# A change to a kernel

A Trainium2 kernel in raw Bass. Each change is traced through the code before it is run; then its result is given, and at the end why.

## The inputs

The reference program's inputs, by name, type and shape:

~~~text
r_user_rep: float32 [512, 512]
r_indices: int32 [512, 50]
L0_rec_item_embeddings: float32 [12500, 512]
L0_rec_W_fuse: float32 [1024, 512]
L0_rec_b_fuse: float32 [512]
L0_rec_W_proj: float32 [512, 12500]
L0_rec_b_proj: float32 [12500]
~~~

## The kernel

This version passes the check below. Parts that the changes do not touch are left out, as marked.

~~~python
from contextlib import ExitStack
import concourse.bass as bass
from concourse import mybir
P = 128
F32 = mybir.dt.float32
F32R = mybir.dt.float32r
I32 = mybir.dt.int32
ALU = mybir.AluOpType
ACT = mybir.ActivationFunctionType
AX_X = mybir.AxisListType.X
TILES = 4
HK = 4
CHUNK = 500
RESIDENT = 8
ROUNDS = 8
UNITS = 7
SLOTS = (11, 11, 17, 17)
LISTING = 2
LISTED = 7
SORTED = 24
RING = 9
USES = tuple(n + (t < LISTING) for t, n in enumerate(SLOTS))
START = tuple(sum(USES[:t]) for t in range(TILES))
HOME_AT = (2, 2, 2, 2)
LAPS_AT = (8, 8, 7, 7)
DVE_FIRST = 7
PE_FIRST = SLOTS[0] - DVE_FIRST
PE_LAST = 0
AHEAD = 5
TURN_EVERY = RESIDENT + 1
HOME_AFTER = (0, 7, 6, 6)
FAR = 1024.0
OUT_SLOTS = 3
BIAS_SLOTS = 8
LO_ROW = 32
def retrieval_scores(nc, user_t_in, indices, table, w_fuse, b_fuse, last_item, w_proj, b_proj, out):
    H, B = user_t_in.shape
    K = indices.shape[1] // TILES
    V = table.shape[0]
    CHUNKS = V // CHUNK
    LAST = V - 1
    COLUMNS = SORTED + K
    assert B == TILES * P and H == HK * P and V % CHUNK == 0 and CHUNKS == RESIDENT + 1 + 2 * ROUNDS
    assert max(SLOTS) + 2 < SORTED < K and AHEAD + 2 * (RESIDENT - 2) == SLOTS[-1] and SLOTS[0] + 2 + LISTED <= SORTED
    user_dram = user_t_in.rearrange("(k p) n -> k p n", p=P)
    wf_dram = w_fuse.rearrange("(s k p) n -> s p k n", s=2, p=P)
    bp_dram = b_proj.rearrange("(a v) -> a v", a=1)
    out_dram = out.rearrange("(t p) v -> t p v", p=P)
    out_pairs = out.rearrange("(q s p) v -> s p q v", q=2, s=2, p=P)
    with ExitStack() as ctx:
        def sb(name, shape, dt=F32):
            return ctx.enter_context(nc.sbuf_tensor(name, shape, dt))
        def sem(name):
            return ctx.enter_context(nc.semaphore(name))
        w_hi = sb("w_hi", [P, 2 * UNITS, 2, CHUNK], F32R)
        w_lo = sb("w_lo", [P, 2 * UNITS, 2, CHUNK], F32R)
        w_raw = sb("w_raw", [P, 2, HK, CHUNK])
        f_hi = sb("f_hi", [P, TILES, HK, P], F32R)
# ... lines 59 to 66 left out
        out_sb = sb("out_sb", [P, OUT_SLOTS, CHUNK])
# ... lines 68 to 82 left out
        listing = sb("listing", [P, LISTING, LISTED, 2])
        list_row = sb("list_row", [P, LISTING], I32)
        list_token = sb("list_token", [P, LISTING])
# ... lines 86 to 88 left out
        with ExitStack() as first:
            def fb(name, shape, dt=F32):
                return first.enter_context(nc.sbuf_tensor(name, shape, dt))
# ... lines 92 to 109 left out
        pair_bias = [[t[:, j, 0:CHUNK] for j in range(2)] for t in (
            s_sum[:, :, :].rearrange("p (a b) n -> p a (b n)", a=2), odd_bias)]
        pair_out = [part_out[:, 0, :, :], part_out[:, 1, :, :], out_sb[:, 0:2, :]]
        pairs_ps = [ctx.enter_context(nc.psum_tensor(f"pair{i}", [P, 2, 512], F32)) for i in range(4)]
        banks = [pairs_ps[i // 2][:, i % 2, :] for i in range(8)]
        idx = out_sb[:, 0, 0:TILES * K].bitcast(I32)
        key = out_sb[:, 0, TILES * K:2 * TILES * K]
        flags = out_sb[:, 1, 0:TILES * K]
        bias_rows = total[:, 0:CHUNK]
        bias_split = f_lo[:, TILES - 1, :, :].rearrange("p k n -> p (k n)")[:, 0:CHUNK]
        bias_pick = f_hi[:, TILES - 1, 0, 0:RESIDENT]
        kept = [ret_t[:, k, :] for k in range(HK)] + [out_sb[:, 2, j * P:(j + 1) * P] for j in range(2)]
        places = out_sb[:, 2, 2 * P:3 * P]
        scratch = part_out[:, :, :, :].rearrange("p a b n -> p (a b n)")
        spots = scratch[:, 0:LISTING * LISTED * P].rearrange("p (t j m) -> p t j m", t=LISTING, j=LISTED)
        later = scratch[:, (LISTING * LISTED) * P:(LISTING * LISTED + 1) * P]
        places_i = ring[:, RING - 1, 0:P].bitcast(I32)
        token = listing[:, 0, 0, 1:2]
        fused_ps = banks[0:HK]
        total_ps = banks[4]
        wide_ps = banks[5:8]
        first_ps = wide_ps[2]
        offset_ps = wide_ps[0][:, 0:2 * LISTING]
        list_ps = wide_ps[1][:, 0:2 * LISTING]
        single_ps = banks[0:TILES]
        b_ps, c_ps = pairs_ps[0], pairs_ps[1]
        a_ps = pairs_ps[2:4]
        first_idx_landed = sem("first_idx_landed")
        idx_landed = sem("idx_landed")
        user_landed = [sem(f"user_landed{k}") for k in range(HK)]
        wf_user_landed = [sem(f"wf_user_landed{k}") for k in range(HK)]
        wf_ret_landed = sem("wf_ret_landed")
        last_landed = sem("last_landed")
        bf_landed = sem("bf_landed")
        bias_rows_landed = sem("bias_rows_landed")
        bias_hi_ready = sem("bias_hi_ready")
        bias_lo_ready = sem("bias_lo_ready")
        w_landed = [[sem(f"w_landed{e}_{h}") for h in range(2)] for e in range(4)]
        bias_landed = [sem(f"bias_landed{s}") for s in range(BIAS_SLOTS)]
        out_stored = [sem(f"out_stored{s}") for s in range(OUT_SLOTS)]
# ... lines 150 to 155 left out
        spots_ready = sem("spots_ready")
        packed = sem("packed")
        listed = sem("listed")
        list_kept = sem("list_kept")
        padded = sem("padded")
        zeroed = sem("zeroed")
        total_zeroed = sem("total_zeroed")
        ident_ready = sem("ident_ready")
        dve_step = sem("dve_step")
# ... lines 165 to 210 left out
        def raw_of(c):
            return c % 4
        def raw_uses(c):
            return c // 4 + 1
        def chunk_unit(of, c, k):
            if c % RESIDENT == 0:
                return (w0_hi, w0_lo)[of][:, k:k + 2, :]
            return (w_hi, w_lo)[of][:, 2 * (c - 1) + k // 2, :, :]
        def chunk_rows(of, c, k):
            if c % RESIDENT == 0:
                return (w0_hi, w0_lo)[of][:, k, :]
            return (w_hi, w_lo)[of][:, 2 * (c - 1) + k // 2, k % 2, :]
        def pair_chunk(i, j):
            return RESIDENT + 1 + 2 * i + j
        def pair_raw(i, j):
            return (2 + j) if i % 2 else (1 - j)
        def b_block(i, k, j):
            return raws[pair_raw(i, j)][:, 2 * k:2 * k + 2, :]
        def unit(of, i, u):
            return (w_hi, w_lo)[of][:, UNITS * (i % 2) + u, :, :]
        B11, T2, B21, T3, T1, T4, B22 = range(UNITS)
        def unit_source(i, u):
            return {B11: b_block(i, 0, 0), B21: b_block(i, 1, 0), B22: b_block(i, 1, 1), T3: b_block(i, 0, 1),
                    T1: t_sums[:, 0, :, :], T2: t_sums[:, 1, :, :], T4: t_sums[:, 1, :, :]}[u]
        def units_made(i, u):
            return UNITS * i + u + 1
        def pair_loads(i):
            return i // 2 + 1
        def static(t):
            return SLOTS[t] + 1
        def place(t, i):
            return (START[t] + i) % RING
        def slot_uses(t, i):
            return (START[t] + i) // RING + 1
        def last_add(t):
            return SLOTS[t] - 1 - PE_LAST if t == 1 else SLOTS[t] - 1
        def adds_done(t, i):
            return (DVE_FIRST if t else 0) + sum(last_add(u) + 1 for u in range(1, t)) + i + 1
        def turn_bank(t):
            return wide_ps[(TURN_EVERY * t - 1) % 3] if t else first_ps
        def group_bank(t, c):
            return wide_ps[(TURN_EVERY * t + c) % 3]
        def group_of(t, c):
            return TILES * c + t if c >= RESIDENT else RESIDENT * t + c
        def wait_evacuated(engine, g):
            if g < RESIDENT:
                engine.wait_ge(first_evacuated, g + 1)
            else:
                engine.wait_ge(evacuated, g - RESIDENT + 1)
        block = ctx.enter_context(nc.Block())
        @block.sync
        def _(sp):
            def load_chunk(c):
                for h in range(2):
                    if c >= 4:
                        sp.wait_ge(lo_ready, 2 * (c - 4) + h + 1)
                    sp.dma_start(raws[raw_of(c)][:, 2 * h:2 * h + 2, :], w_proj[c, :, 2 * h:2 * h + 2, :])\
                      .then_inc(w_landed[raw_of(c)][h], 16)
            def load_bias(c):
                sp.dma_start(bias[:, c % BIAS_SLOTS:c % BIAS_SLOTS + 1, 0:CHUNK],
                             bp_dram[:, c * CHUNK:(c + 1) * CHUNK].unsqueeze(1).to_broadcast([P, 1, CHUNK]))\
                  .then_inc(bias_landed[c % BIAS_SLOTS], 16)
            def store(t, c):
                g = group_of(t, c)
                wait_evacuated(sp, g)
                sp.dma_start(out_dram[t, :, c * CHUNK:(c + 1) * CHUNK], out_sb[:, g % OUT_SLOTS, :])\
                  .then_inc(out_stored[g % OUT_SLOTS], 16)
            sp.dma_start(idx[:, 0:K], indices[:, 0:K]).then_inc(first_idx_landed, 16)
            for k in range(HK):
                sp.dma_start(wf_user[:, k, :], wf_dram[0, :, k, :]).then_inc(wf_user_landed[k], 16)
                if k == 0:
                    sp.dma_start(idx[:, K:TILES * K], indices[:, K:TILES * K]).then_inc(idx_landed, 16)
            sp.dma_start(last_rows[:], last_item.to_broadcast([P, H])).then_inc(last_landed, 16)
            load_chunk(0)
            sp.wait_ge(total_zeroed, 1)
# ... lines 286 to 301 left out
            def load_block(i, k, j):
                sp.dma_start(b_block(i, k, j), w_proj[pair_chunk(i, j), :, 2 * k:2 * k + 2, :])\
                  .then_inc(pair_landed[pair_raw(i, j)][k], 16)
            def load_pair(i):
                for j in range(2):
                    for k in range(2):
                        load_block(i, k, j)
            def load_pair_bias(i):
                for j in range(2):
                    c = pair_chunk(i, j)
                    sp.dma_start(pair_bias[i % 2][j].unsqueeze(1),
                                 bp_dram[:, c * CHUNK:(c + 1) * CHUNK].unsqueeze(1).to_broadcast([P, 1, CHUNK]))\
                      .then_inc(pair_bias_landed[i % 2][j], 16)
            def store_pair(i, n):
                e = 4 * i + n
                half, j = ((0, 0), (1, 1), (1, 0), (0, 1))[n]
                c = pair_chunk(i, j)
                sp.wait_ge(pair_evacuated, e + 1)
                sp.dma_start(out_pairs[half, :, :, c * CHUNK:(c + 1) * CHUNK], pair_out[e % OUT_SLOTS])\
                  .then_inc(pair_stored[e % OUT_SLOTS], 16)
# ... lines 322 to 373 left out
        def _(pool):
# ... lines 375 to 377 left out
            nc.gpsimd.iota(places_i, pattern=[[1, P]], base=1, channel_multiplier=0).then_inc(numbered, 1)
            nc.gpsimd.iota(list_row[:, 0:1], pattern=[[0, 1]], base=1, channel_multiplier=1).then_inc(numbered, 1)
            pool.wait_ge(zeroed, 1)
            nc.gpsimd.affine_select(out=ident[:], in_=ident[:], compare_op=ALU.not_equal, fill=1.0, base=0,
                                    pattern=[[-1, P]], channel_multiplier=1).then_inc(ident_ready, 1)
            def gather(to, column, **how):
                return nc.gpsimd.indirect_dma_start(
                    out=to, out_offset=None, in_=table,
                    in_offset=bass.IndirectOffsetOnAxis(ap=column, axis=0), **how)
            def place_free(t, i):
# ... lines 388 to 394 left out
                elif u == 0 and j >= DVE_FIRST:
                    pool.wait_ge(slot_summed, j - DVE_FIRST + 1)
                elif j > last_add(u):
                    pool.wait_ge(late_summed, j - last_add(u))
                else:
                    pool.wait_ge(added, adds_done(u, j))
            def gather_home(t):
                if t:
                    pool.wait_ge(home_added, t)
                gather(home[:], rows[:, t, 0:1]).then_inc(home_landed[t], 16)
            def more_laps(t):
                if t == 0:
                    pool.wait_ge(laps_ready, 1)
                pool.wait_ge(rest_ready, t + 1)
                laps = pool.value_load(laps_i[0:1, t:t + 1], min_val=2, max_val=COLUMNS - SLOTS[t])
                with pool.Fori(1, laps) as lap:
                    pool.wait_ge(lap_row_set[t], lap)
                    pool.wait_ge(home_landed[t], lap * 16)
                    pool.sem_inc(lap_ready, 1)
                    gather(home[:], lap_row[:, t:t + 1], compute_op=ALU.add).then_inc(home_landed[t], 16)
            for t in range(TILES):
                for i in range(USES[t]):
# ... lines 417 to 424 left out
                    if i == SLOTS[t]:
                        pool.wait_ge(listed, t + 1)
                    place_free(t, i)
                    skip = {} if t == 0 and i < RING else {"bounds_check": LAST - 1, "oob_is_err": False}
# ... lines 429 to 431 left out
        def _(act):
            for k in range(HK):
                act.dma_start(user_t[:, k, :], user_dram[k]).then_inc(user_landed[k], 16)
            def split_hi(c, halves=(0, 1)):
                for h in halves:
                    act.wait_ge(w_landed[raw_of(c)][h], 16 * raw_uses(c))
                    if c >= RESIDENT and h == 0:
                        act.wait_ge(projected, group_of(TILES - 1, c - RESIDENT) + 1)
                    nc.scalar.copy(chunk_unit(0, c, 2 * h), raws[raw_of(c)][:, 2 * h:2 * h + 2, :])\
                      .then_inc(hi_ready, 1)
            def keep(i):
                nc.scalar.activation(kept[i], ident[:], ACT.Copy, scale=mask[:, 0, DVE_FIRST + i + 1:DVE_FIRST + i + 2])\
                  .then_inc(kept_ready, 1)
            def mean(t):
                act.wait_ge(ret_turned, t + 1)
                if t:
                    act.wait_ge(fused, HK * t)
                for k in range(HK):
                    nc.scalar.mul(ret_t[:, k, :], turn_bank(t)[:, k * P:(k + 1) * P], 1.0 / K).then_inc(ret_ready, 1)
            def fused_hi(t, parts=range(HK)):
                for n in parts:
                    act.wait_ge(fused, HK * t + n + 1)
                    nc.scalar.activation(f_hi[:, t, n, :], fused_ps[n][:, t * P:(t + 1) * P], ACT.Identity,
                                         bias=bf_col[:, n:n + 1]).then_inc(f_hi_ready, 1)
            def keep_last(j):
                act.wait_ge(mask_ready, 2)
                act.wait_ge(fused, HK)
                nc.scalar.activation(ret_t[:, j, :], ident[:], ACT.Copy,
                                     scale=mask[:, 1, last_add(1) + j + 2:last_add(1) + j + 3]).then_inc(kept_ready, 1)
            def evacuate_first(c):
                act.wait_ge(projected, c + 1)
                if c >= OUT_SLOTS:
                    act.wait_ge(out_stored[c % OUT_SLOTS], 16 * (c // OUT_SLOTS))
                nc.scalar.copy(out_sb[:, c % OUT_SLOTS, :], group_bank(0, c)[:, 0:CHUNK]).then_inc(first_evacuated, 1)
            def store_first(c):
                act.wait_ge(first_evacuated, c + 1)
                act.dma_start(out_dram[0, :, c * CHUNK:(c + 1) * CHUNK], out_sb[:, c % OUT_SLOTS, :])\
                  .then_inc(out_stored[c % OUT_SLOTS], 16)
            act.wait_ge(ident_ready, 1)
            act.wait_ge(mask_ready, 1)
            for i in range(PE_FIRST):
                keep(i)
            nc.scalar.copy(bias_pick, ident[:, 0:RESIDENT]).then_inc(bias_hi_ready, 1)
            act.wait_ge(bias_hi_ready, 1)
            nc.scalar.copy(bias_pick[LO_ROW:LO_ROW + RESIDENT, :],
                           ident[LO_ROW:LO_ROW + RESIDENT, LO_ROW:LO_ROW + RESIDENT]).then_inc(bias_hi_ready, 1)
            act.wait_ge(bias_rows_landed, 32)
            nc.scalar.copy(bias_split, bias_rows).then_inc(bias_hi_ready, 1)
            act.wait_ge(packed, LISTING)
            split_hi(0)
            split_hi(1)
            mean(0)
            split_hi(2, (0,))
            act.wait_ge(bf_landed, 16)
            fused_hi(0)
            split_hi(2, (1,))
            split_hi(3)
            for c in range(RESIDENT):
                if c == RESIDENT - 1:
                    mean(1)
                evacuate_first(c)
# ... lines 493 to 495 left out
                if c < 2:
                    split_hi(4, (c,))
                elif c == 2:
                    split_hi(5)
                elif c < 5:
                    split_hi(6, (c - 3,))
                elif c < 7:
                    split_hi(7, (c - 5,))
            fused_hi(1)
# ... lines 505 to 507 left out
            def s_hi_of(q):
                act.wait_ge(s_summed, q + 1)
                nc.scalar.copy(s_hi[:, q, :, :, :].rearrange("p a k n -> p (a k n)"),
                               s_sum[:, :, :].rearrange("p a n -> p (a n)")).then_inc(s_hi_ready, 1)
            def unit_hi_of(i, u):
# ... lines 513 to 520 left out
                elif i == 1:
                    act.wait_ge(projected, group_of(TILES - 1, 1 + (UNITS + u) // 2) + 1)
                elif u in (B21,):
                    act.wait_ge(c_done, i - 1)
# ... lines 525 to 529 left out
            def keep_sum(i, n):
                act.wait_ge(a_done, 4 * i + n + 1)
                if n == 1 and i:
                    act.wait_ge(pair_evacuated, 4 * (i - 1) + 4)
                elif n == 2:
                    act.wait_ge(pair_evacuated, 4 * i + 1)
                elif n == 0 and i:
                    act.wait_ge(pair_evacuated, 4 * (i - 1) + 2)
                nc.scalar.copy(kept_sums[n % 2], a_ps[i % 2][:, :, 0:CHUNK]).then_inc(sum_kept, 1)
            def seed_b(i):
                act.wait_ge(pair_bias_landed[i % 2][1], 16 * (i // 2 + 1))
                if i:
                    act.wait_ge(pair_evacuated, 4 * (i - 1) + 4)
                else:
                    act.wait_ge(evacuated, TILES * RESIDENT - RESIDENT + 2)
                nc.scalar.copy(b_ps[:, :, 0:CHUNK], pair_bias[i % 2][1].unsqueeze(1).to_broadcast([P, 2, CHUNK]))\
                  .then_inc(b_seeded, 1)
            def seed_c(i):
                act.wait_ge(pair_bias_landed[i % 2][0], 16 * (i // 2 + 1))
                if i:
                    act.wait_ge(pair_evacuated, 4 * (i - 1) + 1)
                else:
                    act.wait_ge(evacuated, TILES * RESIDENT - RESIDENT + 4)
                nc.scalar.copy(c_ps[:, :, 0:CHUNK], pair_bias[i % 2][0].unsqueeze(1).to_broadcast([P, 2, CHUNK]))\
                  .then_inc(c_seeded, 1)
# ... lines 555 to 588 left out
        def _(dve):
            steps = [0]
            def then(instruction):
                steps[0] += 1
                instruction.then_inc(dve_step, 1)
                dve.wait_ge(dve_step, steps[0])
            def keys(a, b):
                here, raw = key[:, a:b], idx[:, a:b]
                then(nc.vector.tensor_scalar(here, raw, 0.0, float(V), ALU.is_lt, ALU.mult))
                then(nc.vector.scalar_tensor_tensor(here, raw, float(LAST), here, ALU.min, ALU.add))
                then(nc.vector.tensor_scalar(here, here, 0.0, -1.0, ALU.max, ALU.mult))
            def number():
                dve.wait_ge(numbered, 1)
                then(nc.vector.tensor_copy(places, places_i))
                dve.wait_ge(numbered, 2)
                then(nc.vector.tensor_copy(listing[:, :, :, 1].rearrange("p t j -> p (t j)"),
                                           list_row[:, 0:1].to_broadcast([P, LISTING * LISTED])))
                nc.vector.tensor_scalar(ones[:], token, 0.0, None, ALU.is_gt).then_inc(places_ready, 1)
                nc.vector.tensor_scalar(later, places, token, None, ALU.is_gt).then_inc(places_ready, 1)
            def key_of(t):
                return key[:, t * K:(t + 1) * K] if t < LISTING else rows[:, t, SORTED:COLUMNS].bitcast(F32)
            def sort(t):
                src = key_of(t)
                for n in range(SORTED // 8):
                    top = key_sorted[:, 8 * n:8 * n + 8]
                    then(nc.vector.max(top, src))
                    if t == 0:
                        nc.vector.tensor_scalar(rows[:, t, 8 * n:8 * n + 8], top, -1.0, None, ALU.mult)\
                          .then_inc(rows_ready, 1)
                    rest = key_left[:, n % 2, :]
                    then(nc.vector.match_replace(out=rest, in_to_replace=top, in_values=src, imm_value=-float(LAST)))
                    src = rest
                if t:
                    nc.vector.tensor_scalar(rows[:, t, 0:SORTED], key_sorted[:], -1.0, None, ALU.mult)\
                      .then_inc(rows_ready, 1)
                nc.vector.tensor_scalar(mask[:, t, :], key_sorted[:], -float(LAST), None, ALU.is_gt)\
                  .then_inc(mask_ready, 1)
                nc.vector.tensor_scalar(lap_row[:, t:t + 1], key_sorted[:, static(t):static(t) + 1], -1.0, None, ALU.mult)\
                  .then_inc(lap_row_set[t], 1)
                if t < LISTING:
                    then(nc.vector.tensor_scalar(listing[:, t, :, 0], key_sorted[:, static(t) + 1:static(t) + 1 + LISTED],
                                                 float(LAST), None, ALU.add))
                nc.vector.tensor_scalar(rows[:, t, SORTED:COLUMNS], src, -1.0, None, ALU.mult)\
                  .then_inc(rest_ready, 1)
                dve.wait_ge(mask_ready, t + 1)
                dve.wait_ge(rows_ready, SORTED // 8 + t)
                dve.wait_ge(rest_ready, t + 1)
            def count():
                then(nc.vector.tensor_scalar(flags, key[:], -float(LAST), None, ALU.is_gt))
                then(nc.vector.tensor_reduce(n_inner[:], flags.rearrange("p (t k) -> p t k", k=K), AX_X, ALU.add))
                nc.vector.tensor_scalar(extras[:], n_inner[:, 0:LISTING], -float(static(0) + 1), 0.0, ALU.add, ALU.max)\
                  .then_inc(counted, 1)
                then(nc.vector.tensor_copy(rows[:, LISTING:TILES, SORTED:COLUMNS].bitcast(F32),
                                           key[:, LISTING * K:TILES * K].rearrange("p (t k) -> p t k", k=K)))
            def count_columns():
                first, rest = most[:, 0:LISTING], most[:, LISTING:TILES]
                base = static(TILES - 1) + 1
                dve.wait_ge(counts_moved, 1)
                then(nc.vector.tensor_reduce(most[:], first_ps[:, :].rearrange("a (t p) -> a t p", p=P), AX_X, ALU.max))
                nc.vector.tensor_scalar(over[:, 0, LISTING:TILES], rest, base + 0.5, float(SORTED - base),
                                        ALU.is_gt, ALU.mult)
                then(nc.vector.tensor_scalar(over[:, 0, 0:LISTING], first, static(0) + 1 + LISTED + 0.5, None, ALU.is_gt))
                nc.vector.tensor_scalar(over[:, 1, LISTING:TILES], rest, SORTED + 0.5, float(K), ALU.is_gt, ALU.mult)
                then(nc.vector.scalar_tensor_tensor(too_many[:], offset_ps[:, LISTING:2 * LISTING], P + 0.5,
                                                    over[:, 0, 0:LISTING], ALU.is_gt, ALU.max))
                nc.vector.scalar_tensor_tensor(offset[:], too_many[:], FAR, offset_ps[:, 0:LISTING], ALU.mult, ALU.add)
                nc.vector.tensor_scalar(first, too_many[:], float(COLUMNS - static(0) - 1), float(static(0) + 1),
                                        ALU.mult, ALU.add)
                then(nc.vector.scalar_tensor_tensor(rest, over[:, 0, LISTING:TILES], float(base),
                                                    over[:, 1, LISTING:TILES], ALU.add, ALU.add))
                nc.vector.tensor_scalar(laps_i[:, 0:LISTING], most[0:1, 0:LISTING], float(SLOTS[0]), None, ALU.subtract)\
                  .then_inc(laps_ready, 1)
                nc.vector.tensor_scalar(laps_i[:, LISTING:TILES], most[0:1, LISTING:TILES], float(SLOTS[-1]), None,
                                        ALU.subtract).then_inc(laps_ready, 1)
            def count_left():
                then(nc.vector.tensor_tensor(taken[:, 1, :], n_inner[:], most[:], ALU.min))
                then(nc.vector.tensor_scalar(taken[:, 0, :], n_inner[:], 1.0, None, ALU.max))
                for a, b in ((0, LISTING), (LISTING, TILES)):
                    m = nc.vector.scalar_tensor_tensor(taken[:, 1, a:b], taken[:, 1, a:b], float(static(a)),
                                                       taken[:, 0, a:b], ALU.max, ALU.subtract)
                then(m)
                nc.vector.scalar_tensor_tensor(n_left[:], taken[:, 1, :], float(K), most[:], ALU.add, ALU.subtract)\
                  .then_inc(n_left_ready, 1)
                dve.wait_ge(n_left_ready, 1)
                dve.wait_ge(last_landed, 16)
            def list_spots(t):
                then(nc.vector.scalar_tensor_tensor(spot[:, t, :], places[:, 0:LISTED], offset[:, t:t + 1],
                                                    mask[:, t, static(t) + 1:static(t) + 1 + LISTED], ALU.add, ALU.mult))
                nc.vector.tensor_tensor(spots[:, t, :, :], places.unsqueeze(1).to_broadcast([P, LISTED, P]),
                                        spot[:, t, :].unsqueeze(2).to_broadcast([P, LISTED, P]), ALU.is_equal)\
                  .then_inc(spots_ready, 1)
            def list_rows(t):
                dve.wait_ge(packed, t + 1)
                nc.vector.tensor_scalar(list_row[:, t:t + 1], list_ps[:, 2 * t:2 * t + 1], -1.0, float(LAST),
                                        ALU.mult, ALU.add).then_inc(listed, 1)
                then(nc.vector.tensor_copy(list_token[:, t:t + 1], list_ps[:, 2 * t + 1:2 * t + 2]))
            def list_taken(t):
                if t:
                    dve.wait_ge(fused, HK)
                nc.vector.tensor_scalar(ret_t[:, PE_LAST, :] if t else kept[PE_FIRST], places, list_token[:, t:t + 1],
                                        None, ALU.is_equal).then_inc(list_kept, 1)
            def add(t, i):
                here = ring[:, place(t, i), :]
                dve.wait_ge(slot_landed[place(t, i)], 16 * slot_uses(t, i))
                if t == 0 and i == 0:
                    nc.vector.tensor_scalar(total_ps[:], here, mask[:, 0, 1:2], None, ALU.mult).then_inc(added, 1)
                    return
                if i == 0:
                    dve.wait_ge(last_added, t + 1)
                elif t and i == HOME_AFTER[t] + 1:
                    dve.wait_ge(home_added, t + 1)
                else:
                    dve.wait_ge(added, adds_done(t, i - 1))
                if i == last_add(t):
                    dve.wait_ge(ret_turned, t)
                nc.vector.scalar_tensor_tensor(total[:] if i == last_add(t) else total_ps[:], here,
                                               mask[:, t, i + 1:i + 2], total_ps[:], ALU.mult, ALU.add).then_inc(added, 1)
            def add_last(t):
                share = n_left[:, t:t + 1]
                if t == 0:
                    dve.wait_ge(added, adds_done(0, DVE_FIRST - 1))
                    nc.vector.scalar_tensor_tensor(total_ps[:], last_rows[:], share, total_ps[:], ALU.mult, ALU.add)\
                      .then_inc(last_added, 1)
                    return
                if t == 1:
                    dve.wait_ge(home_added, 1)
                else:
                    dve.wait_ge(added, adds_done(t - 1, last_add(t - 1)))
                nc.vector.tensor_scalar(total_ps[:], last_rows[:], share, None, ALU.mult).then_inc(last_added, 1)
            def add_home(t):
                if t == 0:
                    dve.wait_ge(padded, 1)
                laps = dve.value_load(laps_i[0:1, t:t + 1], min_val=2, max_val=COLUMNS - SLOTS[t])
                if t == 0:
                    dve.wait_ge(last_added, 1)
                else:
                    dve.wait_ge(added, adds_done(t, HOME_AFTER[t]))
                with dve.Fori(1, laps) as lap:
                    dve.wait_ge(home_landed[t], lap * 16 + 16)
                    nc.vector.tensor_copy(lap_row[:, t:t + 1], rows[:, t, bass.ds(lap + static(t), 1)])\
                      .then_inc(lap_row_set[t], 1)
                dve.wait_ge(home_landed[t], laps * 16)
                nc.vector.tensor_tensor(total_ps[:] if t else total[:], total_ps[:], home[:], ALU.add).then_inc(home_added, 1)
            def split_lo(c, halves=(0, 1)):
                for h in halves:
                    dve.wait_ge(hi_ready, 2 * c + h + 1)
                    raw, hi, lo = raws[raw_of(c)], chunk_unit(0, c, 2 * h), chunk_unit(1, c, 2 * h)
                    step = 1 if c < RESIDENT else 2
                    for k in range(0, 2, step):
                        m = nc.vector.tensor_tensor(lo[:, k:k + step, :], raw[:, 2 * h + k:2 * h + k + step, :],
                                                    hi[:, k:k + step, :].bitcast(F32), ALU.subtract)
                    m.then_inc(lo_ready, 1)
            def bias_lo():
                dve.wait_ge(bias_hi_ready, 3)
                nc.vector.tensor_tensor(bias_split[LO_ROW:LO_ROW + RESIDENT, :], bias_rows[LO_ROW:LO_ROW + RESIDENT, :],
                                        bias_split[LO_ROW:LO_ROW + RESIDENT, :].bitcast(F32), ALU.subtract)\
                  .then_inc(bias_lo_ready, 1)
            def fused_lo(t, parts=range(HK)):
                for n in parts:
                    dve.wait_ge(f_hi_ready, HK * t + n + 1)
                    nc.vector.scalar_tensor_tensor(f_lo[:, t, n, :], fused_ps[n][:, t * P:(t + 1) * P],
                                                   bf_col[:, n:n + 1], f_hi[:, t, n, :].bitcast(F32),
                                                   ALU.add, ALU.subtract).then_inc(f_ready, 1)
            def evacuate(t, c):
# ... lines 753 to 760 left out
                else:
                    ps, row = single_ps[t], one_bias[:, 0:CHUNK]
                    if t == 0:
                        dve.wait_ge(one_bias_landed, 16)
                nc.vector.tensor_tensor(out_sb[:, g % OUT_SLOTS, :], ps[:, 0:CHUNK], row, ALU.add).then_inc(evacuated, 1)
            def add_pair(t, i):
                add(t, i)
                add(t, i + 1)
# ... lines 769 to 785 left out
            def s_lo_of(q):
                dve.wait_ge(s_hi_ready, q + 1)
                nc.vector.tensor_tensor(s_lo[:, q, :, :, :].rearrange("p a k n -> p (a k n)"),
                                        s_sum[:, :, :].rearrange("p a n -> p (a n)"),
                                        s_hi[:, q, :, :, :].rearrange("p a k n -> p (a k n)").bitcast(F32),
                                        ALU.subtract).then_inc(s_lo_ready, 1)
# ... lines 792 to 812 left out
            def unit_lo_of(i, u):
                dve.wait_ge(unit_hi, units_made(i, u))
                nc.vector.tensor_tensor(unit(1, i, u), unit_source(i, u), unit(0, i, u).bitcast(F32), ALU.subtract)\
                  .then_inc(unit_lo, 1)
            def evacuate_pair(i, n):
                e = 4 * i + n
                if n == 0:
                    dve.wait_ge(c_done, i + 1)
                    dve.wait_ge(sum_kept, 3 * i + 1)
                    ps, with_it = c_ps, kept_sums[0]
                elif n == 1:
                    dve.wait_ge(b_done, 2 * i + 1)
                    dve.wait_ge(sum_kept, 3 * i + 3)
                    ps, with_it = b_ps, kept_sums[0]
                elif n == 2:
                    dve.wait_ge(a_done, 4 * i + 4)
                    ps, with_it = a_ps[i % 2], pair_bias[i % 2][0].unsqueeze(1).to_broadcast([P, 2, CHUNK])
                else:
                    dve.wait_ge(b_done, 2 * i + 2)
                    ps, with_it = b_ps, kept_sums[1]
                if e >= OUT_SLOTS:
                    dve.wait_ge(pair_stored[e % OUT_SLOTS], 16 * (e // OUT_SLOTS))
                elif e == 2:
                    for s in range(2):
                        dve.wait_ge(out_stored[s], 16 * len(range(s, TILES * (RESIDENT + 1), OUT_SLOTS)))
                nc.vector.tensor_tensor(pair_out[e % OUT_SLOTS], ps[:, :, 0:CHUNK], with_it, ALU.add)\
                  .then_inc(pair_evacuated, 1)
            number()
            dve.wait_ge(first_idx_landed, 16)
            keys(0, K)
            sort(0)
            dve.wait_ge(idx_landed, 16)
            keys(K, TILES * K)
            count()
            sort(1)
            sort(2)
            count_columns()
            list_spots(0)
            for i in range(4):
                add(0, i)
            list_rows(0)
            list_taken(0)
            list_spots(1)
            for i in range(4, DVE_FIRST):
                add(0, i)
            bias_lo()
            count_left()
            add_last(0)
            dve.wait_ge(laps_ready, 2)
            add_home(0)
            split_lo(0)
            list_rows(1)
            split_lo(1)
            fused_lo(0, (0,))
            add_last(1)
            fused_lo(0, (1,))
            add(1, 0)
            fused_lo(0, (2, 3))
            add(1, 1)
            list_taken(1)
            split_lo(2)
            add(1, 2)
            add(1, 3)
            split_lo(3)
            add(1, 4)
            add(1, 5)
            split_lo(4)
            add(1, 6)
            add(1, 7)
            split_lo(5)
            add_home(1)
            split_lo(6)
            for i in range(8, last_add(1) + 1):
                add(1, i)
            split_lo(7)
            for t in range(TILES):
                for c in range(RESIDENT):
                    if t + 1 < TILES and t and c < RESIDENT - 2:
# ... lines 891 to 894 left out
                    if t == 1 and c == 1:
                        sort(3)
                    if t + 2 < TILES and c >= RESIDENT - 2:
                        if c == RESIDENT - 2:
# ... lines 899 to 969 left out
        def _(pe):
            def user_part(k):
                pe.wait_ge(user_landed[k], 16)
                pe.wait_ge(wf_user_landed[k], 16)
                for n in range(HK):
                    m = nc.tensor.matmul(fused_ps[n][:, :], wf_user[:, k, n * P:(n + 1) * P], user_t[:, k, :],
                                         start=(k == 0), stop=(k == HK - 1))
                return m
            def sum_in(rows_in, taken, first=False, last=False, ps=first_ps):
                for k in range(HK):
                    m = nc.tensor.matmul(ps[:, k * P:(k + 1) * P], rows_in[:, k * P:(k + 1) * P], taken,
                                         start=(first and k == 0), stop=last, skip_group_check=True)
                return m
            def turn_slots():
                wait_evacuated(pe, group_of(0, RESIDENT - 3))
                for j in range(PE_LAST + 1):
                    i = last_add(1) + 1 + j
                    if j < PE_LAST:
                        pe.wait_ge(kept_ready, PE_FIRST + j + 1)
                    else:
                        pe.wait_ge(list_kept, 2)
                    pe.wait_ge(slot_landed[place(1, i)], 16 * slot_uses(1, i))
                    sum_in(ring[:, place(1, i), :], ret_t[:, j, :], first=(j == 0), ps=turn_bank(1)).then_inc(late_summed, 1)
            def turn_sum(t):
                if t == 1:
                    pe.wait_ge(added, adds_done(1, last_add(1)))
                    sum_in(total[:], ident[:], last=True, ps=turn_bank(1)).then_inc(ret_turned, 1)
                    return
                wait_evacuated(pe, group_of(t - 1, RESIDENT - 3))
                pe.wait_ge(added, adds_done(t, last_add(t)))
                for k in range(HK):
                    m = nc.tensor.transpose(turn_bank(t)[:, k * P:(k + 1) * P], total[:, k * P:(k + 1) * P], ident[:])
                m.then_inc(ret_turned, 1)
            def fuse(t):
                if t == 0:
                    pe.wait_ge(wf_ret_landed, 16)
                for n in range(HK):
                    for k in range(HK):
                        if n == 0:
                            pe.wait_ge(ret_ready, HK * t + k + 1)
                        m = nc.tensor.matmul(fused_ps[n][:, t * P:(t + 1) * P], wf_ret[:, k, n * P:(n + 1) * P],
                                             ret_t[:, k, :], start=False, stop=(k == HK - 1), skip_group_check=True)
                    m.then_inc(fused, 1)
            def project(t, c, ps, first=False, halfway=None, begun=False):
                for k in range(HK):
# ... lines 1015 to 1021 left out
                    for f, w, begin in ((f_hi, hi, k == 0 and not begun), (f_hi, lo, False), (f_lo, hi, False)):
                        m = nc.tensor.matmul(ps[:, 0:CHUNK], f[:, t, k, :], w, start=begin,
                                             stop=(f is f_lo and k == HK - 1))
                m.then_inc(projected, 1)
            def project_resident(t, c, halfway=None):
                g = group_of(t, c)
                if t and c < 2:
                    wait_evacuated(pe, g - 2)
                elif g >= 3:
                    wait_evacuated(pe, g - 3)
                if g == 0:
                    pe.wait_ge(bias_lo_ready, 1)
                    pe.wait_ge(listed, LISTING)
                if t == 0:
                    nc.tensor.matmul(group_bank(t, c)[:, 0:CHUNK],
                                     bias_pick[:, c:c + 1].to_broadcast([P, P]),
                                     bias_split, start=True, stop=False)
                project(t, c, group_bank(t, c), first=(c == 0), halfway=halfway, begun=(t == 0))
            def sum_slot(i):
                if i < SLOTS[0]:
                    pe.wait_ge(kept_ready, i - DVE_FIRST + 1)
                else:
                    pe.wait_ge(list_kept, 1)
                pe.wait_ge(slot_landed[place(0, i)], 16 * slot_uses(0, i))
                return sum_in(ring[:, place(0, i), :], kept[i - DVE_FIRST], first=(i == DVE_FIRST), last=(i == SLOTS[0]))
            def pack_list(t):
                pe.wait_ge(spots_ready, t + 1)
                for j in range(LISTED):
                    m = nc.tensor.matmul(list_ps[:, 2 * t:2 * t + 2], spots[:, t, j, :], listing[:, t, j, :],
                                         start=(j == 0), stop=(j == LISTED - 1), skip_group_check=True)
                m.then_inc(packed, 1)
            user_part(0)
            pe.wait_ge(ident_ready, 1)
            pe.wait_ge(counted, 1)
            for t in range(TILES):
                nc.tensor.matmul(first_ps[:, t * P:(t + 1) * P], n_inner[:, t:t + 1].to_broadcast([P, P]), ident[:],
                                 start=True, stop=True)
            pe.wait_ge(places_ready, 2)
            nc.tensor.matmul(offset_ps[:, 0:LISTING], later, extras[:], start=True, stop=True)
            nc.tensor.matmul(offset_ps[:, LISTING:2 * LISTING], ones[:, 0:1].to_broadcast([P, P]), extras[:],
                             start=True, stop=True).then_inc(counts_moved, 1)
            user_part(1)
            user_part(2)
            pack_list(0)
            user_part(3).then_inc(user_fused, 1)
            pack_list(1)
            pe.wait_ge(laps_ready, 2)
            for i in range(DVE_FIRST, USES[0]):
                if i == SLOTS[0]:
                    pe.wait_ge(home_added, 1)
                    sum_in(total[:], ident[:])
                m = sum_slot(i)
                m.then_inc(slot_summed if i < SLOTS[0] else ret_turned, 1)
            fuse(0)
            for t in range(TILES):
                for c in range(RESIDENT):
                    halfway = t + 1 if c == RESIDENT - 1 and t + 1 < TILES else None
                    if halfway == 1:
# ... lines 1080 to 1085 left out
            def block_product(i, u, ps, rows_of, start=False, stop=False, pairs=range(2)):
                pe.wait_ge(unit_lo, units_made(i, u))
                for q in pairs:
                    for k in range(2):
                        f, f_rest = rows_of(q, k)
                        hi, lo = unit(0, i, u)[:, k, :], unit(1, i, u)[:, k, :]
                        nc.tensor.matmul(ps[:, q, 0:CHUNK], f, hi, start=start and k == 0, stop=False,
                                         skip_group_check=True)
                        nc.tensor.matmul(ps[:, q, 0:CHUNK], f, lo, start=False, stop=False, skip_group_check=True)
                        m = nc.tensor.matmul(ps[:, q, 0:CHUNK], f_rest, hi, start=False, stop=stop and k == 1,
                                             skip_group_check=True)
                return m
            def f_rows(half, k0):
                return lambda q, k: (f_hi[:, 2 * q + half, k0 + k, :], f_lo[:, 2 * q + half, k0 + k, :])
            def s_rows(n):
                return lambda q, k: (s_hi[:, q, n, k, :], s_lo[:, q, n, k, :])
            pe.wait_ge(evacuated, TILES * RESIDENT - RESIDENT)
            for i in range(ROUNDS):
                a = a_ps[i % 2]
                if i >= 2:
                    pe.wait_ge(pair_evacuated, 4 * (i - 2) + 3)
                block_product(i, B11, a, f_rows(0, 0), start=True).then_inc(a_done, 1)
                if i:
                    pe.wait_ge(pair_evacuated, 4 * (i - 1) + 2)
                    block_product(i - 1, B22, b_ps, s_rows(3), stop=True).then_inc(b_done, 1)
                else:
                    project(TILES - 1, RESIDENT, single_ps[TILES - 1])
# ... lines 1113 to 1115 left out
                pe.wait_ge(c_seeded, i + 1)
                block_product(i, B21, c_ps, f_rows(0, 2), stop=True).then_inc(c_done, 1)
                pe.wait_ge(sum_kept, 3 * i + 2)
                block_product(i, T3, a, s_rows(2)).then_inc(a_done, 1)
                pe.wait_ge(b_seeded, i + 1)
                block_product(i, T1, b_ps, s_rows(0)).then_inc(b_done, 1)
                pe.wait_ge(sum_kept, 3 * i + 3)
                block_product(i, T4, a, f_rows(1, 2), stop=True).then_inc(a_done, 1)
            pe.wait_ge(pair_evacuated, 4 * (ROUNDS - 1) + 2)
            for q in range(2):
                block_product(ROUNDS - 1, B22, b_ps, s_rows(3), stop=True, pairs=(q,)).then_inc(last_done, 1)
def kernel(**inputs):
    import numpy as np
# ... lines 1129 to 1145 left out
    for name, a in laid.items():
        arrays[name] = np.ascontiguousarray(a)
        args.append(nc.dram_tensor(name, a.shape, mybir.dt.from_np(a.dtype), kind="ExternalInput").ap())
    shape = (user.shape[0], w_proj.shape[1])
    args.append(nc.dram_tensor("logits", shape, F32, kind="ExternalOutput").ap())
# ... lines 1151 to 1154 left out
~~~

## The check

Each version is built for the chip and then run in the instruction-level simulator with its race detector on. The run must end, and the outputs must be finite and agree with the reference within bounds. A version can fail by a data race, a semaphore race, a deadlock, NaN or inf, wrong values, a read of memory that it has not written, or a refusal by the build. The simulator fills memory that was never written with NaN and refuses most reads of bytes that still belong to an earlier tile. The race detector takes semaphore waits and drains, with what follows from them, as order. Queue order serves between TensorE's matmuls and transposes, except in the row-tile case below; on another engine it does not order a compute instruction's write after an earlier compute instruction's read, whatever the distance. It also counts as data races, when nothing orders them, two engines on one PSUM bank and 32-partition quadrant, reads included; two matmuls from different row tiles of one tiling mode into one bank and quadrant; and two Pool instructions in which different Q7 cores both read or both write the same 16 partitions, the cores being counted from each operand's start partition. A wait on an engine's compute instruction covers its earlier compute instructions. Most reads of SBUF or PSUM bytes last written under another tensor's name are refused, padding included.

## Change 1, to the kernel above

~~~diff
--- before.py
+++ after.py
@@ -33,6 +33,7 @@
 OUT_SLOTS = 3
 BIAS_SLOTS = 8
 LO_ROW = 32
+WARM = 13
 def retrieval_scores(nc, user_t_in, indices, table, w_fuse, b_fuse, last_item, w_proj, b_proj, out):
     H, B = user_t_in.shape
     K = indices.shape[1] // TILES
@@ -121,8 +122,10 @@
         kept = [ret_t[:, k, :] for k in range(HK)] + [out_sb[:, 2, j * P:(j + 1) * P] for j in range(2)]
         places = out_sb[:, 2, 2 * P:3 * P]
         scratch = part_out[:, :, :, :].rearrange("p a b n -> p (a b n)")
-        spots = scratch[:, 0:LISTING * LISTED * P].rearrange("p (t j m) -> p t j m", t=LISTING, j=LISTED)
-        later = scratch[:, (LISTING * LISTED) * P:(LISTING * LISTED + 1) * P]
+        warm = w_hi[:, 2 * UNITS - 1, :, :].rearrange("p k n -> p (k n)")
+        spots = [flat[:, 0:LISTED * P].rearrange("p (j m) -> p j m", j=LISTED) for flat in (
+            scratch, out_sb[:, 0:2, :].rearrange("p a n -> p (a n)"))]
+        later = scratch[:, LISTED * P:(LISTED + 1) * P]
         places_i = ring[:, RING - 1, 0:P].bitcast(I32)
         token = listing[:, 0, 0, 1:2]
         fused_ps = banks[0:HK]
@@ -130,10 +133,11 @@
         wide_ps = banks[5:8]
         first_ps = wide_ps[2]
         offset_ps = wide_ps[0][:, 0:2 * LISTING]
-        list_ps = wide_ps[1][:, 0:2 * LISTING]
+        list_ps = [wide_ps[1 + t][:, 0:2] for t in range(LISTING)]
         single_ps = banks[0:TILES]
         b_ps, c_ps = pairs_ps[0], pairs_ps[1]
         a_ps = pairs_ps[2:4]
+        warm_ready = sem("warm_ready")
         first_idx_landed = sem("first_idx_landed")
         idx_landed = sem("idx_landed")
         user_landed = [sem(f"user_landed{k}") for k in range(HK)]
@@ -460,6 +464,8 @@
                                      scale=mask[:, 1, last_add(1) + j + 2:last_add(1) + j + 3]).then_inc(kept_ready, 1)
             def evacuate_first(c):
                 act.wait_ge(projected, c + 1)
+                if c == 0:
+                    act.wait_ge(packed, LISTING)
                 if c >= OUT_SLOTS:
                     act.wait_ge(out_stored[c % OUT_SLOTS], 16 * (c // OUT_SLOTS))
                 nc.scalar.copy(out_sb[:, c % OUT_SLOTS, :], group_bank(0, c)[:, 0:CHUNK]).then_inc(first_evacuated, 1)
@@ -477,7 +483,7 @@
                            ident[LO_ROW:LO_ROW + RESIDENT, LO_ROW:LO_ROW + RESIDENT]).then_inc(bias_hi_ready, 1)
             act.wait_ge(bias_rows_landed, 32)
             nc.scalar.copy(bias_split, bias_rows).then_inc(bias_hi_ready, 1)
-            act.wait_ge(packed, LISTING)
+            act.wait_ge(packed, 1)
             split_hi(0)
             split_hi(1)
             mean(0)
@@ -674,14 +680,14 @@
             def list_spots(t):
                 then(nc.vector.scalar_tensor_tensor(spot[:, t, :], places[:, 0:LISTED], offset[:, t:t + 1],
                                                     mask[:, t, static(t) + 1:static(t) + 1 + LISTED], ALU.add, ALU.mult))
-                nc.vector.tensor_tensor(spots[:, t, :, :], places.unsqueeze(1).to_broadcast([P, LISTED, P]),
+                nc.vector.tensor_tensor(spots[t], places.unsqueeze(1).to_broadcast([P, LISTED, P]),
                                         spot[:, t, :].unsqueeze(2).to_broadcast([P, LISTED, P]), ALU.is_equal)\
                   .then_inc(spots_ready, 1)
             def list_rows(t):
                 dve.wait_ge(packed, t + 1)
-                nc.vector.tensor_scalar(list_row[:, t:t + 1], list_ps[:, 2 * t:2 * t + 1], -1.0, float(LAST),
+                nc.vector.tensor_scalar(list_row[:, t:t + 1], list_ps[t][:, 0:1], -1.0, float(LAST),
                                         ALU.mult, ALU.add).then_inc(listed, 1)
-                then(nc.vector.tensor_copy(list_token[:, t:t + 1], list_ps[:, 2 * t + 1:2 * t + 2]))
+                then(nc.vector.tensor_copy(list_token[:, t:t + 1], list_ps[t][:, 1:2]))
             def list_taken(t):
                 if t:
                     dve.wait_ge(fused, HK)
@@ -721,6 +727,7 @@
                 laps = dve.value_load(laps_i[0:1, t:t + 1], min_val=2, max_val=COLUMNS - SLOTS[t])
                 if t == 0:
                     dve.wait_ge(last_added, 1)
+                    dve.wait_ge(bias_lo_ready, 1)
                 else:
                     dve.wait_ge(added, adds_done(t, HOME_AFTER[t]))
                 with dve.Fori(1, laps) as lap:
@@ -837,6 +844,7 @@
                         dve.wait_ge(out_stored[s], 16 * len(range(s, TILES * (RESIDENT + 1), OUT_SLOTS)))
                 nc.vector.tensor_tensor(pair_out[e % OUT_SLOTS], ps[:, :, 0:CHUNK], with_it, ALU.add)\
                   .then_inc(pair_evacuated, 1)
+            nc.vector.memset(warm[:, 0:2 * P].bitcast(F32), 1.0).then_inc(warm_ready, 1)
             number()
             dve.wait_ge(first_idx_landed, 16)
             keys(0, K)
@@ -845,23 +853,19 @@
             keys(K, TILES * K)
             count()
             sort(1)
-            sort(2)
             count_columns()
             list_spots(0)
-            for i in range(4):
+            for i in range(DVE_FIRST):
                 add(0, i)
             list_rows(0)
             list_taken(0)
-            list_spots(1)
-            for i in range(4, DVE_FIRST):
-                add(0, i)
-            bias_lo()
             count_left()
             add_last(0)
+            bias_lo()
             dve.wait_ge(laps_ready, 2)
             add_home(0)
             split_lo(0)
-            list_rows(1)
+            list_spots(1)
             split_lo(1)
             fused_lo(0, (0,))
             add_last(1)
@@ -869,12 +873,15 @@
             add(1, 0)
             fused_lo(0, (2, 3))
             add(1, 1)
+            split_lo(2, (0,))
+            list_rows(1)
             list_taken(1)
-            split_lo(2)
+            split_lo(2, (1,))
             add(1, 2)
             add(1, 3)
             split_lo(3)
             add(1, 4)
+            sort(2)
             add(1, 5)
             split_lo(4)
             add(1, 6)
@@ -1031,7 +1038,11 @@
                     wait_evacuated(pe, g - 3)
                 if g == 0:
                     pe.wait_ge(bias_lo_ready, 1)
-                    pe.wait_ge(listed, LISTING)
+                    pe.wait_ge(listed, 1)
+                elif g == 1:
+                    pack_list(1)
+                elif g == 2:
+                    pe.wait_ge(list_kept, LISTING)
                 if t == 0:
                     nc.tensor.matmul(group_bank(t, c)[:, 0:CHUNK],
                                      bias_pick[:, c:c + 1].to_broadcast([P, P]),
@@ -1047,9 +1058,12 @@
             def pack_list(t):
                 pe.wait_ge(spots_ready, t + 1)
                 for j in range(LISTED):
-                    m = nc.tensor.matmul(list_ps[:, 2 * t:2 * t + 2], spots[:, t, j, :], listing[:, t, j, :],
+                    m = nc.tensor.matmul(list_ps[t], spots[t][:, j, :], listing[:, t, j, :],
                                          start=(j == 0), stop=(j == LISTED - 1), skip_group_check=True)
                 m.then_inc(packed, 1)
+            pe.wait_ge(warm_ready, 1)
+            for x in range(WARM):
+                nc.tensor.matmul(total_ps[:, 0:2 * P], warm[:, 0:P], warm[:, 0:2 * P], start=True, stop=True)
             user_part(0)
             pe.wait_ge(ident_ready, 1)
             pe.wait_ge(counted, 1)
@@ -1064,7 +1078,6 @@
             user_part(2)
             pack_list(0)
             user_part(3).then_inc(user_fused, 1)
-            pack_list(1)
             pe.wait_ge(laps_ready, 2)
             for i in range(DVE_FIRST, USES[0]):
                 if i == SLOTS[0]:
~~~

### Trace

1. Hunks in order.
- `WARM = 13` is a new constant.
- `warm` names `w_hi` unit 13, flattened. `spots` becomes a pair: `scratch[:, 0:896]` and the first 896 floats of `out_sb[:, 0:2, :]`. `later` moves to `scratch[:, 896:1024]`.
- `list_ps` becomes two views: `wide_ps[1][:, 0:2]` (bank 6) and `wide_ps[2][:, 0:2]` (bank 7). `warm_ready` is new.
- `evacuate_first(0)` gains a wait for `packed` 2. ACT's wait before `split_hi(0)` drops from 2 to 1.
- `list_spots` and `list_rows` use the new views.
- `add_home(0)` gains a wait on `bias_lo_ready`.
- On DVE, a memset of `warm` comes first; `sort(2)`, `list_spots(1)`, `list_rows(1)`, `list_taken(1)` and `bias_lo` move later; `split_lo(2)` is halved.
- On PE, g 0 waits `listed` 1, g 1 runs `pack_list(1)`, g 2 waits `list_kept` 2. Thirteen warm matmuls write bank 4, and the early `pack_list(1)` goes.

2. Are the warm operands written before they are read? `nc.vector.memset(warm[:, 0:2 * P].bitcast(F32), 1.0)` writes 256 of unit 13's 1000 columns under the name `w_hi`. The matmuls read columns 0:128 and 0:256 after `pe.wait_ge(warm_ready, 1)`. The output is 256 fp32 columns, 1 KiB, inside one bank. The value 1.0 has no low bits to lose when read as F32R. The Trainium skill does not say that an F32R operand must come from an F32R write, so this access keeps a small build risk.

3. Who next touches bank 4 and unit 13? `add(0, 0)` overwrites all of `total_ps[:]` from DVE. It follows `dve.wait_ge(counts_moved, 1)` in `count_columns`, and that increment sits on a PE matmul issued after the warm ones. Matmuls complete in program order (the Trainium skill, TensorE page), so bank 4 is quiet by then. Unit 13 is rewritten by `split_hi(7, (1,))`, at ACT's c = 6, after `projected` reached 7. Both are ordered.

4. Does `spots[1]` destroy live data in `out_sb`? It covers `idx`, `key` and `flags`. Reads of `key` by `count`, `sort(0)` and `sort(1)` all pass through `then` or the closing waits of `sort`. `sort(2)` runs after the overwrite, but `key_of(2)` is `rows[:, t, SORTED:COLUMNS].bitcast(F32)`, copied in `count` under `then`. `sort(3)` reads likewise. `places` and `kept[4]` lie in `out_sb[:, 2]`, outside. No live byte is lost.

5. Can ACT overwrite `spots[1]` while PE reads it? `evacuate_first(0)` waits `projected` 1, which precedes `pack_list(1)`, so that alone would be too little. The added `act.wait_ge(packed, LISTING)` covers the seven matmuls, and c = 1 follows it on ACT. For c = 2 the target is `out_sb[:, 2]`, holding `places`. ACT waits `projected` 3; PE issued group 2 after `pe.wait_ge(list_kept, LISTING)`, and `list_taken(1)`, the last reader of `places`, makes that second increment. `kept[4]` was read by `sum_slot(11)` much earlier. Closed by those waits.

6. Is ACT's weaker wait before `split_hi(0)` enough? `packed` 1 covers `pack_list(0)`, the reader of `spots[0]`, and the earlier PE read of `later`. The second list no longer uses `scratch`. Whatever the chunk-0 units share with `scratch` is therefore free.

7. Bank 6: `list_rows(0)` reads both columns, the second after the `listed` increment. PE writes bank 6 again only at group 1, after `pe.wait_ge(bias_lo_ready, 1)` at g 0. `bias_lo` comes after `list_rows(0)` on DVE, so the second read is covered as well.

8. Bank 7: `pack_list(1)` writes it at g 1. Its previous uses are the matmuls of `n_inner` on PE, `count_columns` (covered by `laps_ready` 2), the sums of tile 0 on PE, and the ACT reads in `mean(0)`. `fuse(0)` waits `ret_ready` 1 to 4, so those reads ended. DVE reads columns 0 and 1 after `packed` 2 while PE projects group 1 in bank 6. PE returns to bank 7 at group 2, `wide_ps[2]`, after `list_kept` 2; `list_taken(1)` follows the copy awaited by `then`. No pair of engines meets there.

9. Does the longer handshake cycle? PE at g 1 needs `spots_ready` 2; DVE reaches `list_spots(1)` after `split_lo(0)`. That needs `hi_ready` 1 and 2, given by ACT after `packed` 1. PE at g 0 needs `fused_lo(0)`, which comes before `list_rows(1)` on DVE. Before `list_rows(1)`, DVE needs `home_added` 1, slots (1,0) and (1,1), and `split_lo(2, (0,))` with `hi_ready` 5; ACT issues that copy right after `mean(0)`. Then `packed` 2 depends only on group 0. PE's g 2 wait needs `list_taken(1)`, which needs `fused` 4, already done. ACT's c = 0 wait feeds `split_hi(4)`, needed by DVE only after `list_taken(1)`. No cycle.

10. Does Pool's order block DVE? Tile 0 slot 11 waits `listed` 1. Before `list_rows(0)`, DVE needs only slots 0 to 6 of tile 0, all gathered before. Laps of tile 0 at slot 8 may wait for DVE's `add_home(0)`, whose printed predecessors need only those slots. Slot 11 of tile 1 waits `listed` 2; DVE has needed only slots 0 and 1 by then. Tile 2's rows come from `sort(2)` after `add(1, 4)`; tile 1's gathers precede tile 2's. Part of `place_free` and the producer of `padded` are left out and are not judged.

11. `bias_lo` now sits directly before `add_home(0)`, which writes `total[:]`, the bytes of `bias_rows`. The DVE read-then-write is closed by `dve.wait_ge(bias_lo_ready, 1)`. ACT's read of the same rows precedes `bias_hi_ready` 3, which `bias_lo` awaits. `add_last(0)` writes only `total_ps`, and its `last_added` is still awaited.

12. Does moving `sort(2)` break state? `count_columns` uses `first_ps` and `offset_ps` data, none from `sort(2)`. `key_sorted` and `key_left` from `sort(1)` are released by its final three waits. `mask_ready` 3 and `rows_ready` 5 still match their order, and `mask[:, 2]` is first needed by tile 2's adds. The halves of `split_lo(2)` keep `lo_ready` at 5, then 6.

13. Weighing: every moved access has a printed wait, and no cycle appears. The riskiest new access is the evacuation of group 0 over `spots[1]`, closed by `act.wait_ge(packed, LISTING)`. The F32 memset read as F32R and the unseen lines are the remaining doubt. The forecast is a pass.

Verdict before the run: it passes the check (chance of passing: 77 in 100).

### Result

The version passed the check.

## Why change 1 passed

A near version failed with a data race:

~~~text
PsumBankConflict: PSUM bank conflict (core 0): PE WRITE(pair3) and the earlier DVE READ(pair3) both use PSUM bank 7, partitions 0-31, and nothing orders them: the earlier instruction is DVE instruction #91 and engine PE is only synchronized with DVE instructions through #90.
Prior Instruction I-1292 : DVE TensorCopy out=[dt.float32@list_token_set+1:[[2, 128], [1, 1]]] in=[dt.float32@pair3_set+513:[[1024, 128], [1, 1]]]  update:S[dve_step]++1
[cut]
~~~

From that version to this one:

~~~diff
--- before.py
+++ after.py
@@ -1043,5 +1043,5 @@
                     pack_list(1)
                 elif g == 2:
-                    pe.wait_ge(listed, LISTING)
+                    pe.wait_ge(list_kept, LISTING)
                 if t == 0:
                     nc.tensor.matmul(group_bank(t, c)[:, 0:CHUNK],
~~~

The tightest place is bank 7. `pack_list(1)` now writes `wide_ps[2]` inside group 1, and `list_rows(1)` reads it twice: a `tensor_scalar` on column 0, which increments `listed`, then a `tensor_copy` on column 1, which increments only `dve_step`. Group 2 on PE writes the same bank through `group_bank(0, 2)`.

`pe.wait_ge(list_kept, LISTING)` keeps this ordered. `list_kept` reaches 2 in `list_taken(1)`, which DVE issues only after `then` has awaited the copy.

The near version waited on `listed` instead. Its message names DVE TensorCopy #91, reading `pair3_set+513`: column 1 of the second 512-column half, bank 7. PE was synchronized only through #90, the `tensor_scalar` issued just before. The PE instruction is named only as a write to `pair3`; it is likely group 2's first bias matmul.

The deciding rule is in the stated check and in the message: two engines on one PSUM bank and 32-partition quadrant need an order, reads included. The Trainium skill's PSUM page states the same hazard for the chip, where it raises `PSUM_COLLISION`. The near version on a chip: not run.

In the kernel before the change, both lists sat in bank 6. The second copy preceded `fused_lo(0)` and `list_taken(1)` on DVE, and group 1 was the next PE writer there.

The trace in hindsight. The forecast was right. Step 8 decided it: it separates the two reads of `list_ps[1]` and closes the second with `list_kept` 2 and the copy awaited by `then`, exactly the line the near version lacks. Step 9's "PE at g 0 needs `fused_lo(0)`" rests on left-out lines of `project`, and step 10 on left-out Pool lines and part of `place_free`. Step 13 ranks the evacuation over `spots[1]` as riskiest; the near run shows bank 7 was equally close. The pass settles, for build and simulator, the doubt on the float32 memset read as F32R, and the absence of a deadlock in that run.

To carry over. When a PSUM result moves into a bank that another engine soon rewrites, list every read of it and check that the rewriter's wait covers the last one; a semaphore raised by the first of two reads does not cover the second.
